# Second-layer combine and LayerNorm stage (`sage_2`): source of the inverse-degree scalar, and depth of the output staging buffer `res2` with its store semaphores

A Trainium2 kernel in raw Bass, reviewed for correctness before it was run.

## The reference

~~~python
import numpy as np
import jax
import jax.numpy as jnp
def _softmax(x, axis=-1):
    return jax.nn.softmax(x, axis=axis)
def _gelu(x):
    return jax.nn.gelu(x, approximate=True)
def _silu(x):
    return jax.nn.silu(x)
def _sigmoid(x):
    return jax.nn.sigmoid(x)
def _layernorm(x, axis=-1, eps=1e-05):
    m = jnp.mean(x, axis=axis, keepdims=True)
    v = jnp.var(x, axis=axis, keepdims=True)
    return (x - m) / jnp.sqrt(v + eps)
def _scatter_add(tgt, idx, src, axis=0):
    return tgt.at[idx].add(src)
def _segment_sum(src, seg, n):
    return jax.ops.segment_sum(src, seg, n)
kernel_name = 'mk_gnn_preln_d2_gnn_r32_6c91e0'
def setup_inputs(seed: int=0):
    np.random.seed(seed)
    _w = jnp.asarray
    def _rec_inputs():
        import jax
        import jax.numpy as jnp
        _gk = jax.random.key(seed)
        x = -0.0003713 + 1 * jax.random.normal(jax.random.fold_in(_gk, 1), (50000, 128), jnp.float32)
        src = jax.random.randint(jax.random.fold_in(_gk, 2), (50000,), 0, 50000, jnp.int32)
        dst = jnp.minimum((50000 * jax.random.uniform(jax.random.fold_in(_gk, 3), (50000,)) ** 2.0).astype(jnp.int32), 49999)
        _o = jnp.argsort(dst, stable=True)
        src = src[_o]
        dst = dst[_o]
        edge_type_2 = jax.random.randint(jax.random.fold_in(_gk, 12), (50000,), 0, 2, jnp.int32)
        return (x, src, dst, edge_type_2)
    x, src, dst, edge_type_2 = _rec_inputs()
    def _L0_gnn_setup():
        import jax, jax.numpy as jnp
        import numpy as np
        N_NODES = 3125
        N_EDGES = 50000
        def _sage_conv(x, src, dst, Wl, b, Wr, n_nodes):
            msgs = x[src]
            agg = jax.ops.segment_sum(msgs, dst, num_segments=n_nodes)
            deg = jax.ops.segment_sum(jnp.ones((src.shape[0],), x.dtype), dst, num_segments=n_nodes)
            agg = agg / jnp.maximum(deg, 1.0)[:, None]
            return agg @ Wl + b + x @ Wr
        key = jax.random.key(seed)
        ks = jax.random.split(key, 8)
        x = jax.random.normal(ks[0], (N_NODES, 128), dtype=jnp.float32)
        edge_index = jax.random.randint(ks[1], (2, N_EDGES), 0, N_NODES, dtype=jnp.int64)
        def lin(k, din, dout):
            return jax.random.normal(k, (din, dout), dtype=jnp.float32) * (1.0 / np.sqrt(din))
        return {'x': x, 'edge_index': edge_index, 'Wl0': lin(ks[2], 128, 256), 'b0': jnp.zeros((256,), jnp.float32), 'Wr0': lin(ks[3], 128, 256), 'Wl1': lin(ks[4], 256, 256), 'b1': jnp.zeros((256,), jnp.float32), 'Wr1': lin(ks[5], 256, 256), 'Wl2': lin(ks[6], 256, 128), 'b2': jnp.zeros((128,), jnp.float32), 'Wr2': lin(ks[7], 256, 128)}
    _L0_gnn_all = _L0_gnn_setup()
    _L0_gnn_in = {k: v for k, v in _L0_gnn_all.items() if k in ('Wl0', 'b0', 'Wr0', 'Wl1', 'b1', 'Wr1', 'Wl2', 'b2', 'Wr2')}
    del _L0_gnn_all
    def _L1_gnn_setup():
        import jax, jax.numpy as jnp
        import numpy as np
        IN_DIM = 128
        OUT_DIM = 128
        N_NODES = 10000
        N_EDGES = 20000
        key = jax.random.key(seed)
        ks = jax.random.split(key, 9)
        X = jax.random.normal(ks[0], (N_NODES, IN_DIM), dtype=jnp.float32)
        edge_index = jax.random.randint(ks[1], (2, N_EDGES), 0, N_NODES, dtype=jnp.int64)
        edge_types = jax.random.randint(ks[2], (N_EDGES,), 0, 2, dtype=jnp.int64)
        s = 1.0 / np.sqrt(IN_DIM)
        W_data = jax.random.uniform(ks[3], (OUT_DIM, IN_DIM), minval=-s, maxval=s, dtype=jnp.float32)
        b_data = jax.random.uniform(ks[4], (OUT_DIM,), minval=-s, maxval=s, dtype=jnp.float32)
        W_control = jax.random.uniform(ks[5], (OUT_DIM, IN_DIM), minval=-s, maxval=s, dtype=jnp.float32)
        b_control = jax.random.uniform(ks[6], (OUT_DIM,), minval=-s, maxval=s, dtype=jnp.float32)
        W_self = jax.random.uniform(ks[7], (OUT_DIM, IN_DIM), minval=-s, maxval=s, dtype=jnp.float32)
        b_self = jax.random.uniform(ks[8], (OUT_DIM,), minval=-s, maxval=s, dtype=jnp.float32)
        return {'X': X, 'edge_index': edge_index, 'edge_types': edge_types, 'W_data': W_data, 'b_data': b_data, 'W_control': W_control, 'b_control': b_control, 'W_self': W_self, 'b_self': b_self}
    _L1_gnn_all = _L1_gnn_setup()
    _L1_gnn_in = {k: v for k, v in _L1_gnn_all.items() if k in ('W_data', 'b_data', 'W_control', 'b_control', 'W_self', 'b_self')}
    del _L1_gnn_all
    return {'x': x, 'src': src, 'dst': dst, 'edge_type_2': edge_type_2, 'L0_gnn_Wl0': _L0_gnn_in['Wl0'], 'L0_gnn_b0': _L0_gnn_in['b0'], 'L0_gnn_Wr0': _L0_gnn_in['Wr0'], 'L0_gnn_Wl1': _L0_gnn_in['Wl1'], 'L0_gnn_b1': _L0_gnn_in['b1'], 'L0_gnn_Wr1': _L0_gnn_in['Wr1'], 'L0_gnn_Wl2': _L0_gnn_in['Wl2'], 'L0_gnn_b2': _L0_gnn_in['b2'], 'L0_gnn_Wr2': _L0_gnn_in['Wr2'], 'L1_gnn_W_data': _L1_gnn_in['W_data'], 'L1_gnn_b_data': _L1_gnn_in['b_data'], 'L1_gnn_W_control': _L1_gnn_in['W_control'], 'L1_gnn_b_control': _L1_gnn_in['b_control'], 'L1_gnn_W_self': _L1_gnn_in['W_self'], 'L1_gnn_b_self': _L1_gnn_in['b_self']}
def reference(x, src, dst, edge_type_2, L0_gnn_Wl0, L0_gnn_b0, L0_gnn_Wr0, L0_gnn_Wl1, L0_gnn_b1, L0_gnn_Wr1, L0_gnn_Wl2, L0_gnn_b2, L0_gnn_Wr2, L1_gnn_W_data, L1_gnn_b_data, L1_gnn_W_control, L1_gnn_b_control, L1_gnn_W_self, L1_gnn_b_self):
    import jax
    import jax.numpy as jnp
    def _L0_gnn_ref(x, edge_index, Wl0, b0, Wr0, Wl1, b1, Wr1, Wl2, b2, Wr2):
        import jax, jax.numpy as jnp
        import numpy as np
        N_NODES = 3125
        N_EDGES = 50000
        def _sage_conv(x, src, dst, Wl, b, Wr, n_nodes):
            msgs = x[src]
            agg = jax.ops.segment_sum(msgs, dst, num_segments=n_nodes)
            deg = jax.ops.segment_sum(jnp.ones((src.shape[0],), x.dtype), dst, num_segments=n_nodes)
            agg = agg / jnp.maximum(deg, 1.0)[:, None]
            return agg @ Wl + b + x @ Wr
        src, dst = (edge_index[0], edge_index[1])
        n = x.shape[0]
        h = jax.nn.relu(_sage_conv(x, src, dst, Wl0, b0, Wr0, n))
        h = jax.nn.relu(_sage_conv(h, src, dst, Wl1, b1, Wr1, n))
        return _sage_conv(h, src, dst, Wl2, b2, Wr2, n)
    def _L1_gnn_ref(X, edge_index, edge_types, W_data, b_data, W_control, b_control, W_self, b_self):
        import jax, jax.numpy as jnp
        import numpy as np
        IN_DIM = 128
        OUT_DIM = 128
        N_NODES = 10000
        N_EDGES = 20000
        src, dst = (edge_index[0], edge_index[1])
        Xs = X[src]
        m_data = Xs @ W_data.T + b_data
        m_ctrl = Xs @ W_control.T + b_control
        msg = jnp.where((edge_types == 0)[:, None], m_data, m_ctrl)
        agg = jax.ops.segment_sum(msg, dst, num_segments=X.shape[0])
        out = agg + (X @ W_self.T + b_self)
        return jax.nn.relu(out)
    edge_index = jnp.stack([src, dst])
    h = jnp.maximum(_layernorm(x, axis=-1), 0.0)
    x = x + _L0_gnn_ref(h, edge_index, L0_gnn_Wl0, L0_gnn_b0, L0_gnn_Wr0, L0_gnn_Wl1, L0_gnn_b1, L0_gnn_Wr1, L0_gnn_Wl2, L0_gnn_b2, L0_gnn_Wr2)
    h = jnp.maximum(_layernorm(x, axis=-1), 0.0)
    x = x + _L1_gnn_ref(h, edge_index, edge_type_2, L1_gnn_W_data, L1_gnn_b_data, L1_gnn_W_control, L1_gnn_b_control, L1_gnn_W_self, L1_gnn_b_self)
    return x
_drawn_inputs = setup_inputs
def setup_inputs(seed=0):
    import zlib
    import numpy as np
    out = dict(_drawn_inputs(seed))
    spreads = {'L0_gnn_b0': (0.0, 0.1), 'L0_gnn_b1': (0.0, 0.1), 'L0_gnn_b2': (0.0, 0.1)}
    factors = {}
    for name, (base, spread) in spreads.items():
        noise = np.random.default_rng([zlib.crc32(name.encode()), seed]).standard_normal(out[name].shape)
        drawn = base * np.exp(spread * noise) if base else spread * noise
        out[name] = jnp.asarray(drawn.astype(out[name].dtype))
    for name, factor in factors.items():
        out[name] = (out[name] * factor).astype(out[name].dtype)
    return out
~~~

## The kernel before

This version passed the check below.

Parts that the change does not touch are left out, as marked.

~~~python
from contextlib import ExitStack
import concourse.bass as bass
from concourse import mybir
ALU = mybir.AluOpType
ACT = mybir.ActivationFunctionType
F32 = mybir.dt.float32
F32R = mybir.dt.float32r
I32 = mybir.dt.int32
P = 128
U = 4
BLK = P * U
R = 4
EPS = 1e-5
PAD_DST = 1 << 20
def peeled_loop(eng, n, body):
    body(0)
    body(1)
    with eng.Fori(2, n - 1) as i:
        body(i)
    body(n - 1)
def wait(eng, sem, value):
    if isinstance(value, int) and value <= 0:
        return
    eng.wait_ge(sem, value)
def build(nc, x, src, dst, etype, Wl0, b0, Wr0, Wl1, b1, Wr1, Wl2, b2, Wr2,
          Wd, bd, Wc, bc, Ws, bs, out):
    N, D = x.shape
    E = src.shape[0]
    H = Wl0.shape[1]
    K = H // P
    NB = -(-max(N, E) // (2 * BLK)) * 2
    NI = -(-NB // R)
    NP = NB * BLK
    FULL = N // BLK
    TAIL = (N - FULL * BLK) // U
    E_FULL = E // BLK
    assert D == P and H == 2 * P and TAIL * U == N - FULL * BLK
    assert (NI - 1) * R <= FULL == NB - 1
    ZROW = NP
    def dram(name, shape, dt=F32):
        return nc.dram_tensor(name, shape, dt, kind="Internal").ap()
# ... lines 42 to 51 left out
    node_t = dram("node_t", (NP, 2))
    def rows_of(t, b):
        return t[at(b, BLK), :].rearrange("(p u) d -> p (u d)", u=U)
    def at(b, size=1):
        return bass.ds(b * size, size)
    def lagged(eng, *stages):
# ... lines 58 to 69 left out
        for t in range(NB, NB + deepest):
            for lag, stage in stages:
                if t - lag < NB:
                    stage(t - lag, (t - lag) % R, (t - lag) // R)
    def in_pass(s):
        return len(range(s, NB, R))
    def uses(s, i):
        return 2 * i + s // 2
    def load_x(sp, tile, b, s, done):
# ... lines 79 to 81 left out
        else:
            sp.dma_start(tile[:, s, 0:U * D], rows_of(x, b)).then_inc(done, 16)
    def accumulate(pe, o, products):
        for n, (lhsT, rhs) in enumerate(products):
            mm = pe.matmul(o, lhsT, rhs, start=(n == 0), stop=(n == len(products) - 1))
        return mm
    with ExitStack() as ctx:
        def sb(name, shape, dt=F32):
            return ctx.enter_context(nc.sbuf_tensor(name, shape, dt))
        phase = []
        def sem(name):
            return phase[0].enter_context(nc.semaphore(name))
# ... lines 94 to 97 left out
        gathered = [ctx.enter_context(nc.semaphore(f"gathered{s}")) for s in range(R)]
        staged = ctx.enter_context(nc.semaphore("staged"))
        lasts_in, firsts_in, carried, carry_added, firsts_stored = (
            ctx.enter_context(nc.semaphore(name))
# ... lines 102 to 104 left out
        bank = [ctx.enter_context(nc.psum_tensor(f"bank{i}", [P, 512], F32)) for i in range(8)]
# ... lines 106 to 111 left out
        M = sb("M", [NB, U, U, NB])
# ... lines 113 to 123 left out
        BIASES = 2 * H + 3 * D
# ... lines 125 to 133 left out
        def prepare(scratch):
            def sb(name, shape, dt=F32):
                return scratch.enter_context(nc.sbuf_tensor(name, shape, dt))
# ... lines 137 to 185 left out
            with nc.Block() as block:
# ... lines 187 to 209 left out
                ALL_CONSTS = 11
                @block.sync
                def _(sp):
# ... lines 213 to 237 left out
                    sp.wait_ge(consts, ALL_CONSTS)
                    sp.dma_start(pa_t[NP:NP + P, :], zeros[:, 0:D]).then_inc(filled, 16)
                    sp.dma_start(pb_t[NP:NP + P, :], zeros[:, :]).then_inc(filled, 16)
                    sp.dma_start(node_t.rearrange("(p k) v -> p (k v)", p=P),
                                 fill[:, :, :].rearrange("p k v -> p (k v)")).then_inc(filled, 16)
                    sp.wait_ge(filled, 48)
                N_W = 16 * (9 + 5 + U)
# ... lines 245 to 370 left out
        def ln_scalars(dve, s, b, std_ready, rstd_ready):
# ... lines 372 to 374 left out
            dve.scalar_tensor_tensor(nbias[:, s, :], mv[:, s, :, 0], -1.0, rstd[:, s, :],
                                     ALU.mult, ALU.mult).then_inc(rstd_ready, 1)
        def layer_norm_x():
            x_in = [sem(f"ln_x_in{s}") for s in range(R)]
# ... lines 379 to 388 left out
            with nc.Block() as block:
                @block.sync
                def _(sp):
# ... lines 392 to 395 left out
                    def store_xb(b, s, i):
                        sp.wait_ge(xb_ready, b + 1)
                        sp.dma_start(rows_of(xb_t, b), own[:, s, U * D:2 * U * D]).then_inc(xb_stored[s], 16)
                    lagged(sp, (3, store_xb), (0, load))
                    for s in range(R):
                        sp.wait_ge(xb_stored[s], 16 * in_pass(s))
                @block.vector
                def _(dve):
                    def statistics(b, s, i):
                        dve.wait_ge(x_in[s], 16 * (i + 1))
                        wait(dve, h_ready, b - R + 1)
                        rows = own[:, s, 0:U * D].rearrange("p (u d) -> p u d", u=U)
                        ln_stats(dve, rows, s, step, U * b).then_inc(mean_var, 1)
                    def scalars(b, s, i):
                        ln_scalars(dve, s, b, std_ready, rstd_ready)
                    def add_b2(b, s, i):
                        wait(dve, xb_stored[s], 16 * i)
                        dve.tensor_tensor(own[:, s, U * D:2 * U * D], own[:, s, 0:U * D],
                                          b2_bc[:, :, :].rearrange("p u d -> p (u d)"), ALU.add).then_inc(xb_ready, 1)
                    lagged(dve, (0, statistics), (0, add_b2), (1, scalars))
                @block.scalar
                def _(act):
# ... lines 418 to 421 left out
                    def apply(b, s, i):
                        act.wait_ge(rstd_ready, 2 * b + 2)
                        wait(act, stored[s % 2], 16 * uses(s, i))
                        for u in range(U):
                            last = act.activation(res[:, s % 2, u * D:(u + 1) * D], own[:, s, u * D:(u + 1) * D],
                                                  ACT.Relu, bias=nbias[:, s, u:u + 1], scale=rstd[:, s, u:u + 1])
                        last.then_inc(h_ready, 1)
                    def store(b, s, i):
                        act.wait_ge(h_ready, b + 1)
                        act.dma_start(rows_of(h0_t, b), res[:, s % 2, 0:U * D]).then_inc(stored[s % 2], 16)
                    lagged(act, (0, deviation), (1, apply), (2, store))
                    for s in range(2):
                        act.wait_ge(stored[s], 16 * (NB // 2))
                @block.gpsimd
                def _(pool):
                    def scatter(b, s, i):
                        wait(pool, scattered[s], 16 * U * i)
                        pool.tensor_copy(stage[:, s, :], sidx_T[:, at(b), :].rearrange("p a u -> p (a u)"))\
                            .then_inc(staged, 1)
                        pool.tensor_copy(pay_stage[:, s, :], payload_T[:, at(b), :, :].rearrange(
                            "p a u v -> p (a u v)")).then_inc(staged, 1)
                        pool.wait_ge(staged, 2 * b + 2)
                        pool.nop(nofuse=True)
                        for u in range(U):
                            pool.indirect_dma_start(
                                node_t, bass.IndirectOffsetOnAxis(stage[:, s, u:u + 1], 0),
                                pay_stage[:, s, 2 * u:2 * u + 2], None,
                                bounds_check=NP - 1, oob_is_err=False).then_inc(scattered[s], 16)
                    lagged(pool, (0, scatter))
                    for s in range(R):
                        pool.wait_ge(scattered[s], 16 * U * in_pass(s))
        def load_node_entries():
            entries = sb("entries", [P, NB, U, 2])
            loaded = sem("ne_loaded")
            split = sem("ne_split")
            with nc.Block() as block:
                @block.sync
                def _(sp):
                    sp.dma_start(entries[:, :, :, :].rearrange("p b u v -> p b (u v)"),
                                 node_t.rearrange("(b p u) v -> p b (u v)", p=P, u=U)).then_inc(loaded, 16)
                @block.vector
                def _(dve):
                    dve.wait_ge(loaded, 16)
                    dve.tensor_copy(node_row[:, :, :], entries[:, :, :, 0]).then_inc(split, 1)
                    dve.reciprocal(node_inv[:, :, :], entries[:, :, :, 1]).then_inc(split, 1)
        def gather_blocks(pool, table, index, width, nth, freed, inv_staged=None):
            def gather(b, s, i):
                if s % 2 == 0:
                    wait(pool, gathered[s], gathers(nth, s, i))
                    wait(pool, gathered[s + 1], gathers(nth, s + 1, i))
                    pool.tensor_copy(stage[:, s:s + 2, :], index[:, bass.ds(b, 2), :]).then_inc(staged, 1)
                wait(pool, freed, b - R + 1)
                if inv_staged is not None:
                    pool.tensor_copy(inv_stage[:, s, :], node_inv[:, at(b), :].rearrange("p a u -> p (a u)"))\
                        .then_inc(inv_staged, 1)
                pool.wait_ge(staged, NB // 2 * nth + 2 * i + s // 2 + 1)
                pool.nop(nofuse=True)
                for u in range(U):
                    pool.indirect_dma_start(raw[:, s, u * width:(u + 1) * width], None, table,
                                            bass.IndirectOffsetOnAxis(stage[:, s, u:u + 1], 0))\
                        .then_inc(gathered[s], 16)
            lagged(pool, (0, gather))
        def run_sums(tag, nth, width, table, index, p_t):
            n_banks = width * U // 512
            hi = sem(tag + "_hi")
            lo = sem(tag + "_lo")
            onehot = sem(tag + "_onehot")
            summed = sem(tag + "_summed")
            out_a = sem(tag + "_out_a")
            out_v = sem(tag + "_out_v")
            stored = [sem(f"{tag}_stored{s}") for s in range(2)]
            size = U * width
            with nc.Block() as block:
                @block.gpsimd
                def _(pool):
                    gather_blocks(pool, table, index, width, nth, lo)
                @block.scalar
                def _(act):
                    def upper(b, s, i):
                        act.wait_ge(gathered[s], gathers(nth, s, i + 1))
                        wait(act, summed, b - 1)
                        act.activation(big_h[:, s % 2, 0:size], raw[:, s, 0:size], ACT.Copy).then_inc(hi, 1)
                    def evacuate(b, s, i):
                        act.wait_ge(summed, b + 1)
                        wait(act, stored[s % 2], 16 * uses(s, i))
                        act.activation(res[:, s % 2, 0:512], bank[s * n_banks][:, :], ACT.Copy).then_inc(out_a, 1)
                    lagged(act, (0, upper), (1, evacuate))
                @block.vector
                def _(dve):
                    def split(b, s, i):
                        wait(dve, summed, b - 1)
                        for u in range(U):
                            last = dve.tensor_scalar(S[:, s % 2, u, :], iota_f[:, :],
                                                     slot_T[:, at(b), u:u + 1].rearrange("p a u -> p (a u)"),
                                                     None, ALU.is_equal)
                        last.then_inc(onehot, 1)
                        dve.wait_ge(gathered[s], gathers(nth, s, i + 1))
                        dve.wait_ge(hi, b + 1)
                        dve.tensor_tensor(big_l[:, s % 2, 0:size], raw[:, s, 0:size],
                                          big_h[:, s % 2, 0:size].bitcast(F32), ALU.subtract).then_inc(lo, 1)
                    def evacuate(b, s, i):
                        dve.wait_ge(summed, b + 1)
                        wait(dve, stored[s % 2], 16 * uses(s, i))
                        dve.tensor_copy(res[:, s % 2, 512:1024], bank[2 * s + 1][:, :]).then_inc(out_v, 1)
                    lagged(dve, (0, split), *([(1, evacuate)] if n_banks == 2 else []))
# ... lines 527 to 542 left out
                def _(sp):
                    def store(b, s, i):
                        sp.wait_ge(out_a, b + 1)
                        if n_banks == 2:
                            sp.wait_ge(out_v, b + 1)
                        sp.dma_start(rows_of(p_t, b), res[:, s % 2, 0:size]).then_inc(stored[s % 2], 16)
                    lagged(sp, (0, store))
                    for s in range(2):
                        sp.wait_ge(stored[s], 16 * (NB // 2))
        def transformed_sums(tag, nth, table, index, Wh, Wl, p_t, relu):
            width = H if Wl is not None else D
            halves = Wl is None
# ... lines 555 to 566 left out
            with nc.Block() as block:
# ... lines 568 to 571 left out
                def _(act):
# ... lines 573 to 583 left out
                    def evacuate(b, s, i):
                        q = s % 2
                        act.wait_ge(dense, b + 1)
                        if not halves:
                            wait(act, stored[q], 16 * uses(s, i))
                        else:
                            wait(act, out, b - 1)
# ... lines 591 to 601 left out
                def _(dve):
                    def split(b, s, i):
# ... lines 604 to 615 left out
                        else:
                            dve.tensor_tensor(big_l[:, s % 2, :], raw[:, s, :], upper, ALU.subtract).then_inc(lo, 1)
                    def lower_sums(b, s, i):
                        wait(dve, dense, b - 1)
# ... lines 620 to 624 left out
                    def add_halves(b, s, i):
                        q = s % 2
                        dve.wait_ge(copied, b + 1)
                        wait(dve, stored[q], 16 * uses(s, i))
                        for n in range(n_banks):
                            last = dve.tensor_tensor(
# ... lines 631 to 663 left out
                def _(sp):
                    def store(b, s, i):
                        sp.wait_ge(out, b + 1)
                        sp.dma_start(rows_of(p_t, b), res[:, s % 2, 0:size]).then_inc(stored[s % 2], 16)
                    lagged(sp, (0, store))
                    for s in range(2):
                        sp.wait_ge(stored[s], 16 * (NB // 2))
        def carry_runs(nth, width, p_t):
            firsts = p_t[0:NP, :].rearrange("(b q) d -> b (q d)", q=BLK)[:, 0:U * width]
            n_banks = width * U // 512
            with nc.Block() as block:
# ... lines 675 to 681 left out
                def _(sp):
                    sp.dma_start(own[0:NB, 0, 0:U * width], firsts).then_inc(firsts_in, 16)
                    sp.wait_ge(carry_added, nth + 1)
                    sp.dma_start(firsts, res[0:NB, 0, 0:U * width]).then_inc(firsts_stored, 16)
                    sp.wait_ge(firsts_stored, 16 * (nth + 1))
                @block.tensor
# ... lines 688 to 697 left out
                def _(dve):
# ... lines 699 to 703 left out
                    last.then_inc(carry_added, 1)
        def mean_rows(dve, b, s, width, nth, i, scaled):
            dve.wait_ge(gathered[s], gathers(nth, s, i + 1))
            for u in range(U):
# ... lines 708 to 711 left out
        def sage_0(nth):
# ... lines 713 to 720 left out
            with nc.Block() as block:
# ... lines 722 to 725 left out
                def _(sp):
                    def load(b, s, i):
                        wait(sp, turned, b - R + 1)
                        sp.dma_start(own[:, s, 0:U * D], rows_of(h0_t, b)).then_inc(own_in[s], 16)
                    lagged(sp, (0, load))
                @block.vector
# ... lines 732 to 744 left out
                def _(act):
# ... lines 746 to 751 left out
                    def relu(b, s, i):
                        q = s % 2
                        act.wait_ge(dense, b + 1)
                        wait(act, stored[q], 16 * uses(s, i))
                        for n in range(2):
                            last = act.activation(res[:, q, n * 512:(n + 1) * 512], bank[4 + 2 * q + n][:, :],
                                                  ACT.Relu)
                        last.then_inc(h_ready, 1)
                    def store(b, s, i):
                        act.wait_ge(h_ready, b + 1)
                        act.dma_start(rows_of(h1_t, b), res[:, s % 2, :]).then_inc(stored[s % 2], 16)
                    lagged(act, (1, upper), (2, relu), (3, store))
                    for s in range(2):
                        act.wait_ge(stored[s], 16 * (NB // 2))
                @block.tensor
                def _(pe):
# ... lines 768 to 789 left out
        def sage_1(nth):
# ... lines 791 to 805 left out
            with nc.Block() as block:
# ... lines 807 to 810 left out
                def _(sp):
                    def load(b, s, i):
                        wait(sp, turned, b - R + 1)
                        sp.dma_start(own[:, s, :], rows_of(h1_t, b)).then_inc(own_in[s], 16)
                    def load_residual(b, s, i):
                        wait(sp, s_out, b - R + 1)
                        sp.dma_start(x1_b[:, s, :], rows_of(xb_t, b)).then_inc(x_in[s], 16)
                    lagged(sp, (0, load), (3, load_residual))
                @block.tensor
# ... lines 820 to 861 left out
                def _(dve):
# ... lines 863 to 877 left out
                    def combine(b, s, i):
# ... lines 879 to 881 left out
                        wait(dve, r_turned, b - 1)
                        wait(dve, stored_r[q], 16 * uses(s, i))
                        for u in range(U):
                            c = slice(u * H, (u + 1) * H)
                            last = dve.scalar_tensor_tensor(
                                res[:, q, c], raw[:, s, c], node_inv[:, at(b), u:u + 1].rearrange("p a u -> p (a u)"),
                                bank[2 + u // 2][:, (u % 2) * H:(u % 2 + 1) * H], ALU.mult, ALU.add)
                        last.then_inc(r_ready, 1)
                    def half_product(n, g):
                        return bank[6 + n][:, :].rearrange("p (u g d) -> p u g d", u=2, g=2)[:, :, g, :]
                    def residual(b, s, i):
                        dve.wait_ge(x_in[s], 16 * (i + 1))
                        dve.wait_ge(dense2, b + 1)
                        for n in range(2):
                            x_rows = x1_b[:, s, n * 2 * D:(n + 1) * 2 * D].rearrange("p (u d) -> p u d", u=2)
                            last = dve.tensor_tensor(x_rows, half_product(n, 0), x_rows, ALU.add)
                        last.then_inc(half_added, 1)
                    def residual_2(b, s, i):
                        q = s % 2
                        dve.wait_ge(half_added, b + 1)
                        wait(dve, stored_s[q], 16 * uses(s, i))
                        for n in range(2):
                            c = slice(n * 2 * D, (n + 1) * 2 * D)
                            last = dve.tensor_tensor(res2[:, q, c].rearrange("p (u d) -> p u d", u=2),
                                                     half_product(n, 1),
                                                     x1_b[:, s, c].rearrange("p (u d) -> p u d", u=2), ALU.add)
                        last.then_inc(s_out, 1)
                    lagged(dve, (4, residual), (1, lower), (4, residual_2), (3, lower_h2), (2, combine))
                @block.scalar
                def _(act):
                    def upper_h2(b, s, i):
                        act.wait_ge(r_turned, b + 1)
                        wait(act, dense2, b - 1)
                        for k in range(K):
                            act.activation(h2_h[:, s % 2, k * 512:(k + 1) * 512], bank[4 + k][:, :], ACT.Relu)\
                                .then_inc(h2_hi, 1)
                    def store_r(b, s, i):
                        act.wait_ge(r_ready, b + 1)
                        act.dma_start(rows_of(h2_t, b), res[:, s % 2, :]).then_inc(stored_r[s % 2], 16)
                    def upper(b, s, i):
                        act.wait_ge(turned, b + 1)
                        wait(act, dense, b - 1)
                        for k in range(K):
                            act.activation(own_h[:, s % 2, k * 512:(k + 1) * 512], bank[k][:, :], ACT.Copy)\
                                .then_inc(hi, 1)
                    def store_s(b, s, i):
                        act.wait_ge(s_out, b + 1)
                        act.dma_start(rows_of(s2_t, b), res2[:, s % 2, 0:U * D]).then_inc(stored_s[s % 2], 16)
                    lagged(act, (3, upper_h2), (3, store_r), (0, upper), (4, store_s))
                    for s in range(2):
                        act.wait_ge(stored_r[s], 16 * (NB // 2))
                        act.wait_ge(stored_s[s], 16 * (NB // 2))
        def sage_2(nth):
            s_in = [sem(f"b2_s_in{s}") for s in range(R)]
            stored = [sem(f"b2_stored{s}") for s in range(2)]
            x_stored = [sem(f"b2_x_stored{s}") for s in range(R)]
            step = sem("b2_step")
            x1_ready = sem("b2_x1")
            inv_staged = sem("b2_inv_staged")
            mean_var = sem("b2_mean_var")
            std_ready = sem("b2_std")
            rstd_ready = sem("b2_rstd")
            h_ready = sem("b2_h")
            turned = sem("b2_turned")
            hi = sem("b2_hi")
            lo = sem("b2_lo")
            dense = sem("b2_dense")
            y_act = sem("b2_y_act")
            y_dve = sem("b2_y_dve")
            with nc.Block() as block:
                @block.gpsimd
                def _(pool):
                    gather_blocks(pool, pa_t, node_row, D, nth, x1_ready, inv_staged)
                @block.sync
                def _(sp):
                    def load(b, s, i):
                        wait(sp, x1_ready, b - R + 1)
                        sp.dma_start(own[:, s, 0:U * D], rows_of(s2_t, b)).then_inc(s_in[s], 16)
                    def store_x1(b, s, i):
                        sp.wait_ge(x1_ready, b + 1)
                        sp.dma_start(rows_of(x1_t, b), x1_b[:, s, :]).then_inc(x_stored[s], 16)
                    lagged(sp, (0, load), (2, store_x1))
                    for s in range(R):
                        sp.wait_ge(x_stored[s], 16 * in_pass(s))
                @block.vector
                def _(dve):
                    def residual(b, s, i):
                        dve.wait_ge(s_in[s], 16 * (i + 1))
                        dve.wait_ge(gathered[s], gathers(nth, s, i + 1))
                        dve.wait_ge(inv_staged, b + 1)
                        wait(dve, x_stored[s], 16 * i)
                        wait(dve, h_ready, b - R + 1)
                        for u in range(U):
                            c = slice(u * D, (u + 1) * D)
                            last = dve.scalar_tensor_tensor(
                                x1_b[:, s, c], raw[:, s, c], inv_stage[:, s, u:u + 1], own[:, s, c],
                                ALU.mult, ALU.add)
                        last.then_inc(x1_ready, 1)
                        dve.wait_ge(x1_ready, b + 1)
                        rows = x1_b[:, s, :].rearrange("p (u d) -> p u d", u=U)
                        ln_stats(dve, rows, s, step, U * b).then_inc(mean_var, 1)
                    def scalars(b, s, i):
                        ln_scalars(dve, s, b, std_ready, rstd_ready)
                    def lower(b, s, i):
                        q = s % 2
                        dve.wait_ge(hi, b + 1)
                        wait(dve, dense, U * (b - 1))
                        dve.tensor_tensor(big_l[:, q, 0:512], bank[q][:, :], big_h[:, q, 0:512].bitcast(F32),
                                          ALU.subtract).then_inc(lo, 1)
                    def evacuate(b, s, i):
                        q = s % 2
                        dve.wait_ge(dense, U * (b + 1))
                        wait(dve, stored[q], 48 * uses(s, i))
                        y = res2[:, q, :].rearrange("p (n u d) -> p n u d", n=3, u=U)
                        dve.tensor_copy(y[:, :, U - 1, :], bank[2 + U - 1][:, 0:3 * D].rearrange(
                            "p (n d) -> p n d", n=3)).then_inc(y_dve, 1)
                    lagged(dve, (1, scalars), (2, lower), (0, residual), (3, evacuate))
                @block.scalar
                def _(act):
                    def deviation(b, s, i):
                        act.wait_ge(mean_var, b + 1)
                        act.activation(std[:, s, :], mv[:, s, :, 1], ACT.Sqrt, bias=eps_c[:, 0:1])\
                            .then_inc(std_ready, 1)
                    def apply(b, s, i):
                        act.wait_ge(rstd_ready, 2 * b + 2)
                        wait(act, turned, b - 1)
                        for u in range(U):
                            last = act.activation(h3_b[:, s % 2, u * D:(u + 1) * D], x1_b[:, s, u * D:(u + 1) * D],
                                                  ACT.Relu, bias=nbias[:, s, u:u + 1], scale=rstd[:, s, u:u + 1])
                        last.then_inc(h_ready, 1)
                    def upper(b, s, i):
                        act.wait_ge(turned, b + 1)
                        wait(act, dense, U * (b - 1))
                        act.activation(big_h[:, s % 2, 0:512], bank[s % 2][:, :], ACT.Copy).then_inc(hi, 1)
                    def evacuate(b, s, i):
                        q = s % 2
                        wait(act, stored[q], 48 * uses(s, i))
                        y = res2[:, q, :].rearrange("p (n u d) -> p n u d", n=3, u=U)
                        for u in range(U - 1):
                            act.wait_ge(dense, U * b + u + 1)
                            act.activation(y[:, :, u, :], bank[2 + u][:, 0:3 * D].rearrange(
                                "p (n d) -> p n d", n=3), ACT.Copy).then_inc(y_act, 1)
                    def store(b, s, i):
                        act.wait_ge(y_act, (U - 1) * (b + 1))
                        act.wait_ge(y_dve, b + 1)
                        for n, t in enumerate((y_t[0:NP, :], y_t[NP:2 * NP, :], self_t)):
                            act.dma_start(rows_of(t, b), res2[:, s % 2, n * U * D:(n + 1) * U * D])\
                                .then_inc(stored[s % 2], 16)
                    lagged(act, (2, upper), (1, apply), (3, evacuate), (0, deviation), (4, store))
                    for s in range(2):
                        act.wait_ge(stored[s], 48 * (NB // 2))
                @block.tensor
                def _(pe):
                    def turn(b, s, i):
                        pe.wait_ge(h_ready, b + 1)
                        wait(pe, lo, b - 1)
                        for u in range(U):
                            mm = pe.transpose(bank[s % 2][:, u * P:(u + 1) * P], h3_b[:, s % 2, u * D:(u + 1) * D],
                                              ident[:, :])
                        mm.then_inc(turned, 1)
                    def product(b, s, i):
                        q = s % 2
                        pe.wait_ge(lo, b + 1)
                        for u in range(U):
                            if u < U - 1:
                                wait(pe, y_act, (U - 1) * (b - 1) + u + 1)
                            else:
                                wait(pe, y_dve, b)
                            c = slice(u * P, (u + 1) * P)
                            accumulate(pe, bank[2 + u][:, 0:3 * D], [
                                (ones_r[:, :], bias3),
                                (big_h[:, q, c], W3h[:, :]), (big_h[:, q, c], W3l[:, :]),
                                (big_l[:, q, c], W3h[:, :])]).then_inc(dense, 1)
                    lagged(pe, (0, turn), (1, product))
        def relational(nth):
            x_in = [sem(f"b3_x_in{s}") for s in range(R)]
            stored = [sem(f"b3_stored{s}") for s in range(2)]
            added = sem("b3_added")
            relu_done = sem("b3_relu")
            o_ready = sem("b3_out")
            with nc.Block() as block:
                @block.gpsimd
                def _(pool):
                    gather_blocks(pool, pa_t, node_row, D, nth, added)
                @block.sync
                def _(sp):
                    def load(b, s, i):
                        wait(sp, o_ready, b - R + 1)
                        sp.dma_start(own[:, s, 0:U * D], rows_of(self_t, b)).then_inc(x_in[s], 16)
                        sp.dma_start(own[:, s, U * D:2 * U * D], rows_of(x1_t, b)).then_inc(x_in[s], 16)
                    lagged(sp, (0, load))
                @block.vector
                def _(dve):
                    def add_self(b, s, i):
                        dve.wait_ge(x_in[s], 32 * (i + 1))
                        dve.wait_ge(gathered[s], gathers(nth, s, i + 1))
                        wait(dve, relu_done, b - 1)
                        dve.tensor_tensor(res2[:, s % 2, 0:U * D], raw[:, s, 0:U * D], own[:, s, 0:U * D], ALU.add)\
                            .then_inc(added, 1)
                    def residual(b, s, i):
                        q = s % 2
                        dve.wait_ge(relu_done, b + 1)
                        if not isinstance(b, int) or b - 2 <= FULL:
                            wait(dve, stored[q], 16 * uses(s, i))
                        dve.tensor_tensor(res[:, q, U * D:2 * U * D], res[:, q, 0:U * D], own[:, s, U * D:2 * U * D],
                                          ALU.add).then_inc(o_ready, 1)
                    lagged(dve, (0, add_self), (1, residual))
                @block.scalar
                def _(act):
                    def relu(b, s, i):
                        act.wait_ge(added, b + 1)
                        wait(act, o_ready, b - 1)
                        act.activation(res[:, s % 2, 0:U * D], res2[:, s % 2, 0:U * D], ACT.Relu).then_inc(relu_done, 1)
                    def store(b, s, i):
                        act.wait_ge(o_ready, b + 1)
                        q = s % 2
                        if isinstance(b, int) and b > FULL:
                            return
                        if isinstance(b, int) and b == FULL:
                            act.dma_start(out[b * BLK:N, :].rearrange("(p u) d -> p (u d)", u=U),
                                          res[0:TAIL, q, U * D:2 * U * D]).then_inc(stored[q], 16)
                        else:
                            act.dma_start(rows_of(out, b), res[:, q, U * D:2 * U * D]).then_inc(stored[q], 16)
                    lagged(act, (0, relu), (2, store))
                    for s in range(2):
                        act.wait_ge(stored[s], 16 * len(range(s, FULL + 1, 2)))
        with ExitStack() as scratch:
            run(prepare, scratch)
        stage = sb("stage", [P, R, U], I32)
        inv_stage = sb("inv_stage", [P, R, U])
        raw = sb("raw", [P, R, U * H])
        own = sb("own", [P, R, U * H])
        big_h = sb("big_h", [P, 2, U * H], F32R)
        big_l = sb("big_l", [P, 2, U * H], F32R)
        own_h = sb("own_h", [P, 2, U * H], F32R)
        own_l = sb("own_l", [P, 2, U * H], F32R)
        S = sb("S", [P, 2, U, P], F32R)
        res = sb("res", [P, 2, U * H])
        res2 = sb("res2", [P, 2, U * 3 * D])
        x1_b = sb("x1_b", [P, R, U * D])
        h3_b = sb("h3_b", [P, 2, U * D])
        stats = sb("stats", [P, R, U, 6])
        mv = sb("mv", [P, R, U, 2])
        std = sb("std", [P, R, U])
        rstd = sb("rstd", [P, R, U])
        nbias = sb("nbias", [P, R, U])
        pay_stage = sb("pay_stage", [P, R, 2 * U])
        half = sb("half", [P, 2, U, D])
        h2_h = sb("h2_h", [P, 2, U * H], F32R)
        h2_l = sb("h2_l", [P, 2, U * H], F32R)
        run(layer_norm_x)
        run(load_node_entries)
        run(run_sums, "a0", 0, D, h0_t, src_T, pa_t)
        run(carry_runs, 0, D, pa_t)
        run(sage_0, 1)
        run(transformed_sums, "a1", 2, h1_t, src_T, W1h[:, 0, :, :], W1l[:, 0, :, :], pb_t, False)
        run(carry_runs, 1, H, pb_t)
        run(sage_1, 3)
        run(transformed_sums, "a2", 4, h2_t, src_T, Wl2_r[:, :, :], None, pa_t, True)
        run(carry_runs, 2, D, pa_t)
        run(sage_2, 5)
        run(run_sums, "a3", 6, D, y_t, srcy_T, pa_t)
        run(carry_runs, 3, D, pa_t)
        run(relational, 7)
INPUTS = ["x", "src", "dst", "edge_type_2", "L0_gnn_Wl0", "L0_gnn_b0", "L0_gnn_Wr0", "L0_gnn_Wl1", "L0_gnn_b1",
          "L0_gnn_Wr1", "L0_gnn_Wl2", "L0_gnn_b2", "L0_gnn_Wr2", "L1_gnn_W_data", "L1_gnn_b_data",
          "L1_gnn_W_control", "L1_gnn_b_control", "L1_gnn_W_self", "L1_gnn_b_self"]
def kernel(**inputs):
# ... lines 1150 to 1154 left out
    for name in INPUTS:
        a = np.ascontiguousarray(inputs[name])
        arrays["in_" + name] = a
        args.append(nc.dram_tensor("in_" + name, a.shape, mybir.dt.from_np(a.dtype), kind="ExternalInput").ap())
    out = nc.dram_tensor("out", inputs["x"].shape, F32, kind="ExternalOutput").ap()
# ... lines 1160 to 1162 left out
~~~

## The change

The change drops the per-block copy of the inverse degrees that GpSimd made into `inv_stage`. VectorE now takes the scalar straight from the resident table `node_inv` at a runtime block offset, as `sage_1` already does. The output staging buffer `res2` goes from two slots to `R` = 4, with one `stored` semaphore per slot. Evacuation of a block's three products then waits for the stores of four blocks earlier instead of two, which gives the store DMAs more time to overlap with compute.

~~~diff
--- before.py
+++ after.py
@@ -463,18 +463,15 @@
                 def _(dve):
                     dve.wait_ge(loaded, 16)
                     dve.tensor_copy(node_row[:, :, :], entries[:, :, :, 0]).then_inc(split, 1)
                     dve.reciprocal(node_inv[:, :, :], entries[:, :, :, 1]).then_inc(split, 1)
-        def gather_blocks(pool, table, index, width, nth, freed, inv_staged=None):
+        def gather_blocks(pool, table, index, width, nth, freed):
             def gather(b, s, i):
                 if s % 2 == 0:
                     wait(pool, gathered[s], gathers(nth, s, i))
                     wait(pool, gathered[s + 1], gathers(nth, s + 1, i))
                     pool.tensor_copy(stage[:, s:s + 2, :], index[:, bass.ds(b, 2), :]).then_inc(staged, 1)
                 wait(pool, freed, b - R + 1)
-                if inv_staged is not None:
-                    pool.tensor_copy(inv_stage[:, s, :], node_inv[:, at(b), :].rearrange("p a u -> p (a u)"))\
-                        .then_inc(inv_staged, 1)
                 pool.wait_ge(staged, NB // 2 * nth + 2 * i + s // 2 + 1)
                 pool.nop(nofuse=True)
                 for u in range(U):
                     pool.indirect_dma_start(raw[:, s, u * width:(u + 1) * width], None, table,
@@ -932,13 +929,12 @@
                         act.wait_ge(stored_r[s], 16 * (NB // 2))
                         act.wait_ge(stored_s[s], 16 * (NB // 2))
         def sage_2(nth):
             s_in = [sem(f"b2_s_in{s}") for s in range(R)]
-            stored = [sem(f"b2_stored{s}") for s in range(2)]
+            stored = [sem(f"b2_stored{s}") for s in range(R)]
             x_stored = [sem(f"b2_x_stored{s}") for s in range(R)]
             step = sem("b2_step")
             x1_ready = sem("b2_x1")
-            inv_staged = sem("b2_inv_staged")
             mean_var = sem("b2_mean_var")
             std_ready = sem("b2_std")
             rstd_ready = sem("b2_rstd")
             h_ready = sem("b2_h")
@@ -950,9 +946,9 @@
             y_dve = sem("b2_y_dve")
             with nc.Block() as block:
                 @block.gpsimd
                 def _(pool):
-                    gather_blocks(pool, pa_t, node_row, D, nth, x1_ready, inv_staged)
+                    gather_blocks(pool, pa_t, node_row, D, nth, x1_ready)
                 @block.sync
                 def _(sp):
                     def load(b, s, i):
                         wait(sp, x1_ready, b - R + 1)
@@ -967,16 +963,15 @@
                 def _(dve):
                     def residual(b, s, i):
                         dve.wait_ge(s_in[s], 16 * (i + 1))
                         dve.wait_ge(gathered[s], gathers(nth, s, i + 1))
-                        dve.wait_ge(inv_staged, b + 1)
                         wait(dve, x_stored[s], 16 * i)
                         wait(dve, h_ready, b - R + 1)
                         for u in range(U):
                             c = slice(u * D, (u + 1) * D)
                             last = dve.scalar_tensor_tensor(
-                                x1_b[:, s, c], raw[:, s, c], inv_stage[:, s, u:u + 1], own[:, s, c],
-                                ALU.mult, ALU.add)
+                                x1_b[:, s, c], raw[:, s, c], node_inv[:, at(b), u:u + 1].rearrange("p a u -> p (a u)"),
+                                own[:, s, c], ALU.mult, ALU.add)
                         last.then_inc(x1_ready, 1)
                         dve.wait_ge(x1_ready, b + 1)
                         rows = x1_b[:, s, :].rearrange("p (u d) -> p u d", u=U)
                         ln_stats(dve, rows, s, step, U * b).then_inc(mean_var, 1)
@@ -988,12 +983,11 @@
                         wait(dve, dense, U * (b - 1))
                         dve.tensor_tensor(big_l[:, q, 0:512], bank[q][:, :], big_h[:, q, 0:512].bitcast(F32),
                                           ALU.subtract).then_inc(lo, 1)
                     def evacuate(b, s, i):
-                        q = s % 2
                         dve.wait_ge(dense, U * (b + 1))
-                        wait(dve, stored[q], 48 * uses(s, i))
-                        y = res2[:, q, :].rearrange("p (n u d) -> p n u d", n=3, u=U)
+                        wait(dve, stored[s], 48 * i)
+                        y = res2[:, s, :].rearrange("p (n u d) -> p n u d", n=3, u=U)
                         dve.tensor_copy(y[:, :, U - 1, :], bank[2 + U - 1][:, 0:3 * D].rearrange(
                             "p (n d) -> p n d", n=3)).then_inc(y_dve, 1)
                     lagged(dve, (1, scalars), (2, lower), (0, residual), (3, evacuate))
                 @block.scalar
@@ -1013,24 +1007,23 @@
                         act.wait_ge(turned, b + 1)
                         wait(act, dense, U * (b - 1))
                         act.activation(big_h[:, s % 2, 0:512], bank[s % 2][:, :], ACT.Copy).then_inc(hi, 1)
                     def evacuate(b, s, i):
-                        q = s % 2
-                        wait(act, stored[q], 48 * uses(s, i))
-                        y = res2[:, q, :].rearrange("p (n u d) -> p n u d", n=3, u=U)
+                        wait(act, stored[s], 48 * i)
+                        y = res2[:, s, :].rearrange("p (n u d) -> p n u d", n=3, u=U)
                         for u in range(U - 1):
                             act.wait_ge(dense, U * b + u + 1)
                             act.activation(y[:, :, u, :], bank[2 + u][:, 0:3 * D].rearrange(
                                 "p (n d) -> p n d", n=3), ACT.Copy).then_inc(y_act, 1)
                     def store(b, s, i):
                         act.wait_ge(y_act, (U - 1) * (b + 1))
                         act.wait_ge(y_dve, b + 1)
                         for n, t in enumerate((y_t[0:NP, :], y_t[NP:2 * NP, :], self_t)):
-                            act.dma_start(rows_of(t, b), res2[:, s % 2, n * U * D:(n + 1) * U * D])\
-                                .then_inc(stored[s % 2], 16)
+                            act.dma_start(rows_of(t, b), res2[:, s, n * U * D:(n + 1) * U * D])\
+                                .then_inc(stored[s], 16)
                     lagged(act, (2, upper), (1, apply), (3, evacuate), (0, deviation), (4, store))
-                    for s in range(2):
-                        act.wait_ge(stored[s], 48 * (NB // 2))
+                    for s in range(R):
+                        act.wait_ge(stored[s], 48 * in_pass(s))
                 @block.tensor
                 def _(pe):
                     def turn(b, s, i):
                         pe.wait_ge(h_ready, b + 1)
@@ -1107,18 +1100,17 @@
                         act.wait_ge(stored[s], 16 * len(range(s, FULL + 1, 2)))
         with ExitStack() as scratch:
             run(prepare, scratch)
         stage = sb("stage", [P, R, U], I32)
-        inv_stage = sb("inv_stage", [P, R, U])
         raw = sb("raw", [P, R, U * H])
         own = sb("own", [P, R, U * H])
         big_h = sb("big_h", [P, 2, U * H], F32R)
         big_l = sb("big_l", [P, 2, U * H], F32R)
         own_h = sb("own_h", [P, 2, U * H], F32R)
         own_l = sb("own_l", [P, 2, U * H], F32R)
         S = sb("S", [P, 2, U, P], F32R)
         res = sb("res", [P, 2, U * H])
-        res2 = sb("res2", [P, 2, U * 3 * D])
+        res2 = sb("res2", [P, R, U * 3 * D])
         x1_b = sb("x1_b", [P, R, U * D])
         h3_b = sb("h3_b", [P, 2, U * D])
         stats = sb("stats", [P, R, U, 6])
         mv = sb("mv", [P, R, U, 2])
~~~

## The check

The check is the build for the chip, then a run in the instruction-level simulator with its race detector on. The run must end, and the outputs must be finite and agree with the reference within bounds. The ways it can end:

A. it passes
B. a data race: two accesses to the same memory (SBUF, PSUM or DRAM) that nothing orders, a PSUM bank conflict among them
C. a semaphore race: a wait that different increments can meet, or an increment or clear that is not ordered with a wait and can change what the wait sees
D. deadlock or hang: instructions wait on each other for ever, whether the build finds the cycle, the simulator stops, or the run times out
E. NaN or inf turns up in an output or on the way
F. wrong values: finite, but they differ from the reference by more than the check allows
G. a read of memory that was never written or still holds another tile's data, or an access out of bounds
H. the build refuses the kernel: no space, an operand or instruction that the hardware rules do not allow, or a check of the builder such as low-precision accumulation
I. the chip stops the program with an error

## The review, before the run

Sizes: N = E = 50000 and BLK = 512, so NB = 98, NI = 25, FULL = 97 and TAIL = 84. Slots 0 and 1 are used 25 times, slots 2 and 3 24 times.

**`res2` reuse in `sage_2`.** ScalarE writes rows u = 0..2 of slot `s`, VectorE writes u = 3, and three DMAs from ScalarE read the slot.
- Before writing, both engines run `wait(..., stored[s], 48 * i)`. Each use of a slot adds 3 × 16 = 48, so 48·i means that every earlier store of the slot has landed.
- No later increment can meet this wait early. The next stores on `stored[s]` are issued only after `act.wait_ge(y_act, (U - 1) * (b + 1))` and `act.wait_ge(y_dve, b + 1)`, both of which follow the two evacuations that waited.
- The reader side is ordered by the same two waits.
- All six uses of the old index are converted: both evacuations, both waits, the DMA source and its increment.
- The closing wait is `48 * in_pass(s)`, that is 1200, 1200, 1152 and 1152, which equals what is issued.

**Deadlock.** Evacuation of block b runs at trip b+3 and needs the stores of b−4, which ScalarE issues at trip b. The old code needed those of b−2, issued at trip b+2. The wait is looser, so no new cycle appears. A lagged `i` inside the hardware loop is at least 1, and the peeled trips have integer `i`, where `wait` skips zero.

**Edges lost with the shorter distance.** The old `stored[q]` wait also told VectorE about later ScalarE progress, so other buffers could have leaned on it.
- `big_l` and `bank[q]` use `hi`, `dense` and `lo`.
- `bank[2 + u]` uses `y_act` and `y_dve`.
- `x1_b`, `mv`, `rstd` and `nbias` use `h_ready, b - R + 1`, and `x1_b` also uses `x_stored`.
- None of these depends on `stored`.

**Removal of `inv_staged`.** Its wait ordered GpSimd's copy before VectorE's read.
- `node_inv` is written once, by the reciprocal in `load_node_entries`, an earlier block. Nothing in `sage_2` writes it.
- `raw` is still ordered by `gathered[s]` on arrival and by `x1_ready` for reuse.
- `stage` is touched only by GpSimd and its own DMAs, guarded by the two `gathered` waits.
- The `staged` count never included the inverse copies, so `NB // 2 * nth + 2 * i + s // 2 + 1` is still right.
- The remaining path in `gather_blocks` is the one that `run_sums` and `relational` already take.

**The runtime scalar operand.** `node_inv[:, at(b), u:u + 1].rearrange("p a u -> p (a u)")` is the same expression that `combine` in `sage_1` passes to `scalar_tensor_tensor`. The shape is [P, 1] fp32. `raw`, `own` and the scalar all start at partition 0, so the Trainium skill's VectorE rule on SBUF inputs in different quadrants is not touched. The largest loop block is 95 and the peeled tail reaches 97, inside 98. The value is bit-identical to the copied one, so numerics do not move.

**Other users of `res2`.** `sage_1` and `relational` index `s % 2`, which is legal in four slots. They run in separate blocks that drain their own reads.

**Space, the place deserving the least trust.** `res2` grows from 12288 to 24576 bytes per partition, and `inv_stage` gives back 64.
- The work buffers listed after `prepare` come to about 136 KB.
- The resident constants are partly out of sight. `M` is 6272 bytes, six index or scalar tables are about 1568 each, `payload_T` is about 3136, and weights and biases are perhaps 25 KB. `entries` adds 3136.
- The total is roughly 185 to 190 KB. The Trainium skill's SBUF page gives about 208 KiB (212992 bytes) usable per partition, so some 20 KB should remain.
- The hidden declarations leave a small doubt.

**Semaphores.** Two more for `stored` and one fewer for `inv_staged` is a net +1. `sage_2` holds about 25 of its own plus the shared ones, far below 256.

**Registers.** Sixteen runtime scalar addresses per VectorE loop body match what `sage_1` already builds.

Chances: A 89%, B 2%, C 1%, D 1%, E 0.5%, F 1%, G 0.5%, H 4.5%, I 0.5%.

Forecast: A

## The result

The version passed the check.

## Which parts matter

Each of these was run through the same check:

- the change without its part at lines 936 to 940 (from `stored = [sem(f"b2_stored{s}") for s in range(2)]`) of the kernel before: was refused by the build ("IndexError: list index out of range /   line 69, in lagged: peeled_loop(eng, NI, body) /   line 17, in peeled_loop: body(1)")
- the change without its part at lines 1017 to 1032 (from `q = s % 2`) of the kernel before: failed with a data race ("RaceCondition: Single-core race (core 0) / WRITE(res2) without proper synchronization with prior op READ(res2) that updates b2_stored0 to 64, but this WRITE only waited on b2_stored0 >= 48. The prior op is SDMA packets on HWDGE queue of Activation (qActDynamicHW) engines 0,1,2,3,4,5,6,7,8,9,10,11,12,13,14,15 (#398 on engine 0). / Prior Instruction I-9995 : ACT DMACopy wait:S[b2_y_dve]>=3 out=[dt.float32@y_t_set+131072:[[512, 128], [1, 512]]] in=[dt.float32@res2_set:[[6144, 128], [1, 512]]] queue=qActDynamicHW mode=Copy oob_is_err=True cce_op=AluOpType.by")

## Why

**The slot period moved together with everything that counts it.** Both evacuations run `48 * i` against `stored[s]` before writing `res2[:, s, :]`. `i` is the number of earlier uses of slot `s`, and each use adds 3 × 16 = 48 through `.then_inc(stored[s], 16)`. Three DMAs share one semaphore, which is safe here because the wait asks for the full sum of the slot's earlier stores and nothing later can fill the count early: the next stores of that slot follow `act.wait_ge(y_act, (U - 1) * (b + 1))` and `act.wait_ge(y_dve, b + 1)`, and the writes those two count come after the slot wait.

**The run without the ScalarE part decides this point.** There ScalarE keeps `q = s % 2` and `stored[s % 2]`, so `stored[0]` counts blocks 0, 2, 4 and so on. VectorE still asks for `48 * i` on it.
- The prior op in the message waits `b2_y_dve>=3`, so b = 2. It writes `y_t_set+131072`, which is 2 × 512 × 128, again block 2, and takes `b2_stored0` to 64.
- VectorE's write for block 4 (s = 0, i = 1) waits only for 48, which block 0's three stores already supply. ScalarE's own wait for block 4 would be 48 × 2 = 96.
- The message does not name the writing engine. VectorE's block 4 is the write these counts fit.

**The semaphore list had to grow too.** With two entries left, the build stops with `IndexError: list index out of range`, under `body(1)`. At lag 3, and with `R` trips per body, `body(1)` covers trips 4 to 7. Trip 5 is block 2, the first to index `stored[2]`.

**The closing wait matches what is issued.** With NB = 98, `48 * in_pass(s)` is 1200, 1200, 1152 and 1152. The old `48 * (NB // 2)` is 2352, which no per-slot semaphore reaches. Keeping it would leave ScalarE waiting after its last store with no increment to come (not run).

**The inverse degrees need no staging.** `node_inv` is written by `dve.reciprocal(node_inv[:, :, :], entries[:, :, :, 1])` in an earlier Block, and nothing printed writes it afterwards. `combine` in `sage_1` already read it on VectorE with the same expression. The copy, its increment and `dve.wait_ge(inv_staged, b + 1)` left together. A wait kept without the copy would never be met, since nothing else raised that semaphore (not run). `raw` keeps its `gathered[s]` wait, and the `staged` count never included the inverse copies.

**The looser wait exposed no other buffer.** Evacuation of block b now needs the stores of b − 4 instead of b − 2. `big_l`, the banks, `x1_b` and the statistics tiles have their own waits on `hi`, `lo`, `dense`, `y_act`, `y_dve`, `h_ready` and `x_stored`. The whole run passed with the race detector on.

**Space.** `res2` doubles to 24576 bytes per partition, and the build accepted it.

**What the evidence does not settle.** No run isolates the `inv_stage` removal, the `res2` shape or VectorE's `evacuate`. The margin left in SBUF and any gain in time are not shown.

## On a chip

The pass covers ordering and values as the simulator models them; whether four slots or the removed GpSimd copy save time on a chip is shown by nothing here. The full-sum wait on a semaphore shared by three DMAs agrees with the Trainium skill's page on DMA bandwidth and descriptors, which says that only the full count means that the data has landed. The same page warns that a later DMA on a shared semaphore can fill the count early; here the `y_act` and `y_dve` waits before each block's stores rule that out.

## The review in hindsight

The forecast was right. The deciding step was to check the wait against its possible sources: "No later increment can meet this wait early", followed by the count that all six uses of the old index are converted. The run with ScalarE's part left out fails on exactly that coupling, with a wait for 48 where block 2's store takes the count to 64.

Space was named as the place deserving the least trust, with the guessed part of the total marked as such; the build closed it.

One real gap is small. For `node_inv` the review said "an earlier block" without naming what orders the two Blocks. `load_node_entries` raises `split`, and no printed line waits for it, so the order likely comes from the end of the Block, or from `run`, whose body is not printed. The same read in `sage_1`, which passed before, was the better argument; the review used that read for the operand form and the register count, not for the order.

## What to carry to other kernels

When the number of slots of a buffer changes, convert the slot index, the semaphore list, the wait's multiplier and the closing wait on every engine that touches the buffer in the stage that takes the new count. Here one engine left on the old period gave a data race, and the list left short stopped the build. Then put numbers to it: increments per use times earlier uses of that slot must equal the wait, and no later DMA on that semaphore may be issued before its issuer knows that the wait has passed or that the counted increments have all landed.
